# A change to a kernel

A Trainium2 kernel in Tile for eight cores. Each change is traced through the code before it is run; then its result is given, and at the end why.

## The inputs

From the reference program:

~~~python
kernel_name = 'mk_adj_resnorm_d4_adj_r2_e2d566'
~~~

The reference program's inputs, by name, type and shape, before any split over the cores:

~~~text
x: bfloat16 [4096, 128]
adj: bfloat16 [4096, 4096]
L0_gnn_W_in: bfloat16 [128, 128]
L0_gnn_W_out: bfloat16 [128, 128]
L1_gnn_t: bfloat16 [1]
L1_gnn_alpha: bfloat16 [1]
L1_gnn_W: bfloat16 [128, 128]
L1_gnn_b: bfloat16 [128]
L2_gnn_W0: bfloat16 [3, 128, 128]
L2_gnn_b0: bfloat16 [128]
L2_gnn_W1: bfloat16 [3, 128, 128]
L2_gnn_b1: bfloat16 [128]
L3_gnn_beta1: bfloat16 [1]
L3_gnn_beta2: bfloat16 [1]
~~~

## The kernel

This version passes the check below. Lines that stand in the diff are not repeated here, as marked.

~~~python
import heapq
from concourse import mybir
import concourse.bass as bass
from concourse.masks import make_identity
F32 = mybir.dt.float32
BF = mybir.dt.bfloat16
OP = mybir.AluOpType
ACT = mybir.ActivationFunctionType
AX = mybir.AxisListType
NC = 8
N = 4096
R = N // NC
H = 128
NT = R // 128
EPS = 1e-5
SHIFT = 20.0
BETA_MAX = 18.0
PIECE = 0.53
LAND = {2: 1.8, 3: 2.6}
def input_shard_spec():
    return {"adj": (("core_a", "core_b", "hbm"), None)}
def kernel(tc, ins, outs):
    nc = tc.nc
    with tc.sbuf_pool(name="persist", bufs=1) as sb, tc.sbuf_pool(name="work", bufs=4) as wk, \
            tc.psum_pool(name="psum", bufs=1) as ps:
# ... lines 26 to 42 stand in the diff
    adj, x = ins["adj"], ins["x"]
    ve, ac, pe, gp = nc.vector, nc.scalar, nc.tensor, nc.gpsimd
    def acc(name, dt=F32, w=512):
        return ps.tile([128, w], dt, name=name, tag="acc", bufs=4)
    def pq_(name, dt=F32, w=512):
        return psq.tile([128, w], dt, name=name, tag="pq", bufs=3)
    def tp_(name, dt=BF, w=512):
        return psq.tile([128, w], dt, name=name, tag="tp", bufs=1)
    A2 = [sb.tile([128, 2, NT, R], BF, name=f"A{q}") for q in range(NT)]
    A = [A2[c // 2][:, c % 2] for c in range(NC)]
    AT = sb.tile([128, NT, NC, R], BF, name="AT")
    X0 = sb.tile([128, NC, NT, H], BF, name="X0")
    xo = sb.tile([128, NT, H], BF, name="xo")
    ident = sb.tile([128, 128], BF, name="ident")
    make_identity(nc, ident[:])
    for c in range(NC):
        if c == 1:
            pid = nc.sync.partition_id()
            nc.sync.dma_start(out=xo[:], in_=x[bass.ds(pid * R, R), :].rearrange("(p t) f -> p t f", t=NT))
        if c == 0:
            for u in range(0, NT, 2):
                nc.sync.dma_start(out=A[0][:, u:u + 2, :],
                                  in_=adj[:, 0:R].rearrange("(p t) j -> p t j", t=NT)[:, u:u + 2, :])
            continue
        if c == NC - 2:
            nc.sync.dma_start(out=X0[:], in_=x.rearrange("(c p t) f -> p c t f", c=NC, t=NT))
        nc.sync.dma_start(out=A[c],
                          in_=adj[:, c * R:(c + 1) * R].rearrange("(p t) j -> p t j", t=NT))
    def wload(name, ap):
        w = sb.tile([128, H], BF, name=name)
        nc.sync.dma_start(out=w[:], in_=ap)
        return w
    Win = wload("Win", ins["L0_gnn_W_in"][:, :])
    Wout = wload("Wout", ins["L0_gnn_W_out"][:, :])
    W1n = wload("W1n", ins["L1_gnn_W"][:, :])
    sc = sb.tile([128, 3], BF, name="sc")
    for i, nm in enumerate(["L1_gnn_alpha", "L3_gnn_beta1", "L3_gnn_beta2"]):
        nc.sync.dma_start(out=sc[:, i:i + 1], in_=ins[nm][:].unsqueeze(0).to_broadcast([128, 1]))
    b1bc = wload("b1bc", ins["L1_gnn_b"][:].unsqueeze(0).to_broadcast([128, H]))
# ... lines 82 to 92 stand in the diff
        return [sb.tile([128, NC, 258], BF, name=f"{name}{q}") for q in range(NT)]
    ga, gb_, gc = (gbuf(n) for n in ("ga", "gb", "gc"))
    G1, G2, GT, GH, GT2 = ([g[:, :, 0:H] for g in l] for l in (ga, gb_, gc, ga, gb_))
    GA = [[g[:] for g in l] for l in (gc, ga)]
    FO = [g[:, :, 0:2 * H].rearrange("p c (t f) -> p c t f", t=2) for g in gb_[:2]]
    PA = sb.tile([128, NC, R + 8], BF, name="PA")
    RA = sb.tile([128, NC, R + 8], BF, name="RA")
    nsem = 1 + 4 * 8
    with tc.collective(replica_groups=[list(range(NC))],
                       shared_outs=[g[:] for g in ga + gb_ + gc + [RA]], sems=nsem) as cc:
        semi = iter(cc.sems)
        link = [cc, semi]
        line = Line()
        arrive = {}
        def send(dst, src, key=None):
            if key is not None:
                arrive[key] = line.now + LAND[len(key[0])]
            cc, semi = link
            s = next(semi)
            inc = cc.remote_dma_broadcast_einops(dst, src, remote_sem=s, repeat="R p f -> S p R f")
            cc.wait_inc(s, inc, acquire=[dst])
        rs = sb.tile([128, NT, NC], F32, name="rs")
        with tc.manual_schedule(engines={mybir.EngineType.PE, mybir.EngineType.DVE, mybir.EngineType.Activation}):
            warm = acc("warm")
            for _ in range(16):
                pe.matmul(warm[:, 0:128], lhsT=ident[:], rhs=ident[:], start=True, stop=True)
            yps = {}
            def l0_mm(it, c):
                if it not in yps:
                    yps[it] = acc(f"yp{it}")
                for q in range(NT):
                    pe.matmul(yps[it][:, 0:128], lhsT=X0[:, c, q, :], rhs=AT[:, q, c, it * 128:(it + 1) * 128],
                              start=(q, c) == (0, 0), stop=(q, c) == (NT - 1, NC - 1))
            for c in range(NC):
                if c == NC - 1:
                    for k in range(NC - 1):
                        l0_mm(0, k)
                pts = [(tp_ if t == 3 else pq_)(f"pt{c}_{t}", BF) for t in range(NT)]
                if c == 0:
                    for t in range(NT):
                        for it in range(2):
                            pe.transpose(pts[t][:, it * 128:(it + 1) * 128], A[c][:, it, t:R:NT], ident[:])
                for t in range(NT):
                    pt = pts[t]
                    for it in range(2 if c == 0 else 0, NT):
                        pe.transpose(pt[:, it * 128:(it + 1) * 128], A[c][:, it, t:R:NT], ident[:])
                    csl = PA[:, c, R + 2 * t:R + 2 * t + 2].bitcast(F32)
                    if t % 2:
                        ac.activation(AT[:, t, c, :], pt[:], ACT.Copy, accum_out=csl)
                    else:
                        ve.tensor_scalar(AT[:, t, c, :], pt[:], 1.0, None, op0=OP.mult, op1=OP.add, accum_out=csl)
                pp = acc(f"pp{c}")
                for it in range(NT):
                    pe.matmul(pp[:], lhsT=xo[:, it, :], rhs=A[c][:, it, :], start=it == 0, stop=it == NT - 1)
                ac.activation(PA[:, c, 0:R], pp[:], ACT.Copy)
                for t in range(NT):
                    junk = wk.tile([128, R], BF, name="junk", bufs=2)
                    ve.tensor_scalar(junk[:], A[c][:, t, :], 1.0, None, op0=OP.mult, op1=OP.add,
                                     accum_out=rs[:, t, c:c + 1])
        s = next(semi)
        inc = cc.remote_dma_broadcast_einops(RA[:], PA[:], remote_sem=s, rearrange="R p S f -> S p R f")
        cc.wait_inc(s, inc, acquire=[RA[:]])
        scf = sb.tile([128, 3], F32, name="scf")
        ve.tensor_copy(out=scf[:], in_=sc[:])
        alpha = scf[:, 0:1]
        om_alpha = sb.tile([128, 1], F32, name="om_alpha")
        ve.tensor_scalar(om_alpha[:], alpha, -1.0, 1.0, op0=OP.mult, op1=OP.add)
        deg = sb.tile([128, NT], F32, name="deg")
        ve.tensor_reduce(deg[:], rs[:], axis=AX.X, op=OP.add)
        def guarded_recip(dst, d, cmp, tag):
            z = wk.tile([128, NT], F32, name=f"z{tag}")
            ve.tensor_scalar(z[:], d, 0.0, None, op0=cmp)
            u = wk.tile([128, NT], F32, name=f"u{tag}")
            if cmp == OP.is_le:
                ve.scalar_tensor_tensor(u[:], d, 0.0, z[:], op0=OP.max, op1=OP.add)
            else:
                ve.tensor_tensor(u[:], d, z[:], op=OP.add)
            ve.reciprocal(dst, u[:])
            return z
        rrow = sb.tile([128, NT], F32, name="rrow")
        guarded_recip(rrow[:], deg[:], OP.is_le, "r")
        inv1 = sb.tile([128, NT], F32, name="inv1")
        od = sb.tile([128, NT], F32, name="od")
        ve.tensor_scalar(od[:], deg[:], alpha, om_alpha[:], op0=OP.mult, op1=OP.add)
        z1 = guarded_recip(inv1[:], od[:], OP.is_equal, "o")
        ve.tensor_scalar(z1[:], z1[:], -1.0, 1.0, op0=OP.mult, op1=OP.add)
        ve.tensor_tensor(inv1[:], inv1[:], z1[:], op=OP.mult)
        cdeg = sb.tile([128, NT], F32, name="cdeg")
        ve.tensor_reduce(cdeg[:], RA[:, :, R:R + 8].bitcast(F32).rearrange("p r t -> p t r"), axis=AX.X, op=OP.add)
        rcol = sb.tile([128, NT], F32, name="rcol")
# ... lines 183 to 242 stand in the diff
            pq = {}
            while todo:
                pick = [(it, q) for it in todo for q in todo[it] if line.now >= arrive.get((key, q), 1e9)]
                if not pick:
                    yield 0.05
                    continue
                it, q = pick[0]
                first, last = len(todo[it]) == NT, len(todo[it]) == 1
# ... lines 251 to 326 stand in the diff
        gp.memset(epsrow[:, 0:1], 0.0)
        gp.memset(epsrow[:, 1:2], EPS)
        bh = sb.tile([128, 1], F32, name="bh")
        ve.tensor_scalar(bh[:], scf[:, 1:2], float(H) ** -0.5, None, op0=OP.mult)
        for l in range(2):
            gp.memset(XN[l][:, :, 256:258], 1.0)
# ... lines 333 to 378 stand in the diff
            line.add(masks(), 2.0)
            yield from cheb(0, G2, "G2", GT, "T1", X2T, tail_h)
            yield from cheb(1, GH, "GH", GT2, "T2", HhT, tail_x3)
            yield from attn((tail_a, tail_b))
        X4 = sb.tile([128, NT, H], BF, name="X4")
        scores = {}
        def score_bank():
            if not scores:
                ps2.__exit__(None, None, None)
                scores["ctx"] = tc.psum_pool(name="psum_scores", bufs=1, reuse_waits="tile")
                scores["pool"] = scores["ctx"].__enter__()
            return scores["pool"]
        def attn(tails):
            po, Ps, done = {}, {}, {}
# ... lines 393 to 399 stand in the diff
                    pe.matmul(s_[:, c, :], lhsT=GA[l][q][:, c, 0:128], rhs=XB[l][:, it, :], start=True, stop=True)
                return s_
            def soft(n, s_):
                l, it, q = groups[n]
                e = wk.tile([128, NC, 128], BF, name="e", bufs=3)
                P = wk.tile([128, NC, 128], BF, name="P", bufs=4)
# ... lines 406 to 417 stand in the diff
                k = count[l, it] = count.get((l, it), 0) + 1
                if k == 1:
                    po[l, it] = acc(f"po{l}_{it}")
                for c in range(NC):
# ... lines 422 to 428 stand in the diff
                n = len(groups)
                ready = [g for g in todo if may_score(*g)] if n - nv < 4 else []
# ... lines 431 to 489 stand in the diff
            if u == 1:
                nc.sync.dma_start(
                    out=outs[0].rearrange("(c p t) f -> p c t f", c=NC, t=NT)[:, :, 2 * h:2 * h + 2, :], in_=FO[h])
        E = mybir.EngineType
        with tc.manual_schedule(engines={E.PE, E.DVE, E.Activation, E.Pool}):
            line.add(l0_main())
            line.run()
        pss, ps3 = scores["pool"], scores["ctx"]
        big = sb.tile([1, 2], F32, name="big")
        ve.tensor_scalar(big[:], scf[0:1, 1:3], -1.0, None, op0=OP.mult)
        ve.tensor_tensor(big[:], big[:], scf[0:1, 1:3], op=OP.max)
        ve.tensor_tensor(big[:, 0:1], big[:, 0:1], big[:, 1:2], op=OP.max)
        flag = sb.tile([1, 1], mybir.dt.int32, name="flag")
        ve.tensor_scalar(flag[:], big[:, 0:1], BETA_MAX, None, op0=OP.is_gt)
    def row_max_attn(l, tail):
        S = AT[:, 0:2].rearrange("p q c i -> p (q c i)").bitcast(F32)
        P = X0[:].rearrange("p c t f -> p (c t f)")
        for it in range(NT):
            for g in range(NC):
                q, c = g // 2, 4 * (g % 2)
                s_ = acc("rs")
                pe.matmul(s_[:], lhsT=XN[l][:, it, 0:128], rhs=GA[l][q][:, c:c + 4, 0:128], start=True, stop=True)
                mt = pss.tile([128, 4, 128], BF, name="mt", tag="s", bufs=2)
                for k in range(4):
                    pe.transpose(mt[:, k, :], A[g][:, k, it * 128:(it + 1) * 128], ident[:])
                sg = S[:, g * R:(g + 1) * R]
                m = wk.tile([128, R], F32, name="P", bufs=4)
                ve.tensor_scalar(m[:], mt[:].rearrange("p k i -> p (k i)"), 0.5, None, op0=OP.is_gt)
                ve.scalar_tensor_tensor(sg, s_[:], scf[:, 1 + l:2 + l], m[:], op0=OP.mult, op1=OP.mult)
                ve.tensor_scalar(m[:], m[:], 1e9, -1e9, op0=OP.mult, op1=OP.add)
                ve.tensor_tensor(sg, sg, m[:], op=OP.add)
            nmx = wk.tile([128, 1], F32, name="ss")
            ve.tensor_reduce(nmx[:], S, axis=AX.X, op=OP.max)
            ve.tensor_scalar(nmx[:], nmx[:], -1.0, None, op0=OP.mult)
            ac.activation(P, S, ACT.Exp, bias=nmx[:])
            po = acc("rpo")
            for g in range(NC):
                q, c = g // 2, 4 * (g % 2)
                pt = pss.tile([128, R], BF, name="rpt", tag="s", bufs=2)
                for k in range(4):
                    j = g * R + k * 128
                    pe.transpose(pt[:, k * 128:(k + 1) * 128], P[:, j:j + 128], ident[:])
                ve.tensor_copy(out=PA[:, g, 0:R], in_=pt[:])
# ... lines 533 to 541 stand in the diff
        with tc.collective(replica_groups=[list(range(NC))], shared_outs=[g[:] for g in ga + gb_[:2]], sems=8) as cc2:
            link[:] = [cc2, iter(cc2.sems)]
            row_max_attn(0, tail_a)
            row_max_attn(1, tail_b)
    ps3.__exit__(None, None, None)
~~~

## The check

Each version is built for the chip and then run in the instruction-level simulator with its race detector on. The run must end, and the outputs must be finite and agree with the reference within bounds. A version can fail by a data race, a semaphore race, a deadlock, NaN or inf, wrong values, a read of memory that it has not written, or a refusal by the build. The simulator fills memory that was never written with NaN and refuses most reads of bytes that still belong to an earlier tile. Tile gives a tile its slot at its first write; tiles of one tag take their slots in the order in which the code first writes them, while other ready work may be reordered; a deadlock over slots is found when the kernel is built.

## Change 1, to the kernel above

~~~diff
--- before.py
+++ after.py
@@ -26,17 +26,39 @@
         _body(tc, nc, ins, outs, sb, wk, ps)
 class Line:
     def __init__(self):
-        self.now, self.n, self.heap = 0.0, 0, []
+        self.now, self.n, self.heap, self.free = 0.0, 0, [], {}
+    def push(self, gen, at, rank=1, want=None, n=None):
+        if n is None:
+            self.n += 1
+            n = self.n
+        heapq.heappush(self.heap, (at, rank, n, gen, want))
     def add(self, gen, after=0.0):
-        self.n += 1
-        heapq.heappush(self.heap, (self.now + after, self.n, gen))
+        self.push(gen, self.now + after)
     def run(self):
         while self.heap:
-            self.now, _, gen = heapq.heappop(self.heap)
+            self.now, rank, n, gen, want = heapq.heappop(self.heap)
+            if want:
+                free = self.free.get(want[0], 0.0)
+                if free > self.now + 1e-6:
+                    self.push(gen, free, rank, want, n)
+                    continue
+                self.free[want[0]] = self.now + want[1]
             try:
-                self.add(gen, next(gen))
+                step = next(gen)
             except StopIteration:
-                pass
+                continue
+            if isinstance(step, tuple):
+                self.push(gen, self.now, step[2], step[:2])
+            else:
+                self.push(gen, self.now + step)
+def on(engine, hop):
+    def run(us, issue, wait=True, rank=0):
+        yield (engine, us, rank)
+        issue()
+        if wait:
+            yield us + hop
+    return run
+V, S, T, G = on("V", 0.14), on("S", 0.16), on("T", 0.17), on("G", 0.22)
 def _body(tc, nc, ins, outs, sb, wk, ps):
     ps2 = tc.psum_pool(name="psum_small", bufs=1)
     psq = ps2.__enter__()
@@ -82,11 +104,12 @@
     Wc = [[wload(f"Wc{l}{k}", ins[f"L2_gnn_W{l}"][k, :, :]) for k in range(3)] for l in range(2)]
     cb = []
     for l in range(2):
-        t = sb.tile([1, H], BF, name=f"cb{l}")
-        nc.sync.dma_start(out=t[:], in_=ins[f"L2_gnn_b{l}"][:].unsqueeze(0))
+        t = sb.tile([128, H], BF, name=f"cb{l}")
+        gp.memset(t[:], 0.0)
+        nc.sync.dma_start(out=t[0:1, :], in_=ins[f"L2_gnn_b{l}"][:].unsqueeze(0))
         cb.append(t)
-    onesrow = sb.tile([1, 128], BF, name="onesrow")
-    ve.memset(onesrow[:], 1.0)
+    ones = sb.tile([128, 128], BF, name="ones")
+    gp.memset(ones[:], 1.0)
     mhalf = sb.tile([128, 2], F32, name="mhalf")
     gp.memset(mhalf[:], -0.5)
     def gbuf(name):
@@ -183,60 +206,52 @@
         guarded_recip(rcol[:], cdeg[:], OP.is_le, "c")
         def ln_stats(v, mv):
             st = wk.tile([128, 6], F32, name="st")
-            ve.bn_stats(st[:], v)
-            yield 0.33
-            ve.bn_aggr(mv, st[:])
-            yield 0.2
+            yield from V(0.2, lambda: ve.bn_stats(st[:], v))
+            yield from V(0.08, lambda: ve.bn_aggr(mv, st[:]))
         def layernorm(v, dst):
             mv = wk.tile([128, 2], F32, name="mv")
             yield from ln_stats(v, mv[:])
             va = wk.tile([128, 1], F32, name="va")
-            ve.tensor_scalar(va[:], mv[:, 1:2], EPS, None, op0=OP.add)
-            yield 0.2
+            yield from V(0.07, lambda: ve.tensor_scalar(va[:], mv[:, 1:2], EPS, None, op0=OP.add))
             rstd = wk.tile([128, 1], F32, name="rstd")
-            gp.tensor_tensor(rstd[:], va[:], mhalf[:, 0:1], op=OP.pow)
-            yield 0.7
-            ve.tensor_scalar(dst, v, mv[:, 0:1], rstd[:], op0=OP.subtract, op1=OP.mult)
-            yield 0.3
-        def transposed(dst, src, scale=None, bank=None):
-            p = tp_("tp", BF, 128)[:, 0:128] if bank is None else bank[:, 256:320].bitcast(BF)
-            pe.transpose(p, src, ident[:])
-            if scale is None:
-                ac.activation(dst, p, ACT.Copy)
-            else:
-                ac.activation(dst, p, ACT.Copy, scale=scale)
+            yield from G(0.51, lambda: gp.tensor_tensor(rstd[:], va[:], mhalf[:, 0:1], op=OP.pow))
+            yield from V(0.26, lambda: ve.tensor_scalar(dst, v, mv[:, 0:1], rstd[:], op0=OP.subtract, op1=OP.mult))
+        def transposed(dst, src, scale=None):
+            p = tp_("tp", BF, 128)[:, 0:128]
+            yield from T(0.07, lambda: pe.transpose(p, src, ident[:]))
+            kw = {} if scale is None else {"scale": scale}
+            yield from S(0.2, lambda: ac.activation(dst, p, ACT.Copy, **kw))
         X1 = sb.tile([128, NT, H], BF, name="X1")
         X1T = sb.tile([128, NT, 128], BF, name="X1T")
         W1T = sb.tile([128, H], BF, name="W1T")
         def l0_main():
+            line.add(transposed(W1T[:], W1n[:]))
             for it in range(NT):
                 for c in range(NC - 1 if it == 0 else 0, NC):
-                    l0_mm(it, c)
-                    yield PIECE / 2
-                line.add(l0_tail(it, yps[it]), 0.15)
+                    yield from T(PIECE / 2, lambda: l0_mm(it, c), False, 1)
+                line.add(l0_tail(it, yps[it]), PIECE / 2 + 0.17)
             yield from main()
         def l0_tail(it, yp):
             yT = wk.tile([128, 128], BF, name="yT")
-            ac.activation(yT[:], yp[:, 0:128], ACT.Copy)
-            yield 0.5
+            yield from S(0.25, lambda: ac.activation(yT[:], yp[:, 0:128], ACT.Copy))
             p1 = pq_("p1")
-            pe.matmul(p1[:, 0:128], lhsT=yT[:], rhs=Win[:], start=True, stop=True)
-            yield 0.3
+            yield from T(0.07, lambda: pe.matmul(p1[:, 0:128], lhsT=yT[:], rhs=Win[:], start=True, stop=True))
             v = wk.tile([128, H], F32, name="v0")
-            ve.scalar_tensor_tensor(v[:], p1[:, 0:128], rrow[:, it:it + 1], xo[:, it, :], op0=OP.mult, op1=OP.add)
+            yield from V(0.26, lambda: ve.scalar_tensor_tensor(v[:], p1[:, 0:128], rrow[:, it:it + 1], xo[:, it, :],
+                                                               op0=OP.mult, op1=OP.add), False)
             while line.now < 4.0:
-                yield 0.2
+                yield 0.1
             p2 = pq_("p2")
-            for r in range(NC):
-                pe.matmul(p2[:, 0:128], lhsT=RA[:, r, it:R:NT], rhs=Wout[:], start=r == 0, stop=r == NC - 1)
-            yield 0.7
+            def out_side():
+                for r in range(NC):
+                    pe.matmul(p2[:, 0:128], lhsT=RA[:, r, it:R:NT], rhs=Wout[:], start=r == 0, stop=r == NC - 1)
+            yield from T(0.55, out_side)
             v2 = wk.tile([128, H], F32, name="v2")
-            ve.scalar_tensor_tensor(v2[:], p2[:, 0:128], rcol[:, it:it + 1], v[:], op0=OP.mult, op1=OP.add)
-            yield 0.3
+            yield from V(0.26, lambda: ve.scalar_tensor_tensor(v2[:], p2[:, 0:128], rcol[:, it:it + 1], v[:],
+                                                               op0=OP.mult, op1=OP.add))
             yield from layernorm(v2[:], X1[:, it, :])
             send(G1[it], X1[:, it, :], ("G1", it))
-            transposed(X1T[:, it, :], X1[:, it, :], om_alpha[:])
-        transposed(W1T[:], W1n[:])
+            yield from transposed(X1T[:, it, :], X1[:, it, :], om_alpha[:])
         def prod(G, key, tag, feat_major, emit, pre=None):
             p = [acc(f"{tag}{it}") for it in range(NT)]
             todo = {it: list(range(NT)) for it in range(NT)}
@@ -251,76 +266,65 @@
                 todo[it].remove(q)
                 if last and pre:
                     pq[it] = pq_("pq")[:, 0:128]
-                    pre(it, pq[it])
-                for c in range(NC):
-                    a = AT[:, q, c, it * 128:(it + 1) * 128]
-                    g = G[q][:, c, :]
-                    pe.matmul(p[it][:, 0:128], lhsT=g if feat_major else a, rhs=a if feat_major else g,
-                              start=first and c == 0, stop=last and c == NC - 1)
-                    if c % 4 == 3:
-                        yield PIECE / 2
+                    yield from T(0.14, lambda: pre(it, pq[it]), False, 1)
+                def some(cs):
+                    for c in cs:
+                        a = AT[:, q, c, it * 128:(it + 1) * 128]
+                        g = G[q][:, c, :]
+                        pe.matmul(p[it][:, 0:128], lhsT=g if feat_major else a, rhs=a if feat_major else g,
+                                  start=first and c == 0, stop=last and c == NC - 1)
+                for c in range(0, NC, 4):
+                    yield from T(PIECE / 2, lambda: some(range(c, c + 4)), False, 1)
                 if last:
                     del todo[it]
-                    line.add(emit(it, p[it], pq.get(it)), 0.18)
+                    line.add(emit(it, p[it], pq.get(it)), PIECE / 2 + 0.17)
+                else:
+                    yield PIECE / 2 - 0.1
         X2 = sb.tile([128, NT, H], BF, name="X2")
         X2T = sb.tile([128, NT, 128], BF, name="X2T")
         def pre1(it, pq):
             pe.matmul(pq, lhsT=X1T[:, it, :], rhs=W1T[:], start=True, stop=False)
         def emit1(it, p, pq):
             y = wk.tile([128, 128], BF, name="y1")
-            ve.tensor_scalar(y[:], p[:, 0:128], alpha, None, op0=OP.mult)
-            yield 0.33
-            pe.matmul(pq, lhsT=y[:], rhs=W1T[:], start=False, stop=True)
-            yield 0.26
+            yield from S(0.25, lambda: ac.activation(y[:], p[:, 0:128], ACT.Copy, scale=alpha))
+            yield from T(0.07, lambda: pe.matmul(pq, lhsT=y[:], rhs=W1T[:], start=False, stop=True))
             v = wk.tile([128, H], F32, name="v0")
-            ve.scalar_tensor_tensor(v[:], pq, inv1[:, it:it + 1], b1bc[:], op0=OP.mult, op1=OP.add)
-            yield 0.33
+            yield from V(0.26, lambda: ve.scalar_tensor_tensor(v[:], pq, inv1[:, it:it + 1], b1bc[:],
+                                                               op0=OP.mult, op1=OP.add))
             v2 = wk.tile([128, H], F32, name="v2")
-            ve.scalar_tensor_tensor(v2[:], v[:], 0.0, X1[:, it, :], op0=OP.max, op1=OP.add)
-            yield 0.33
+            yield from V(0.2, lambda: ve.scalar_tensor_tensor(v2[:], v[:], 0.0, X1[:, it, :], op0=OP.max, op1=OP.add))
             yield from layernorm(v2[:], X2[:, it, :])
             send(G2[it], X2[:, it, :], ("G2", it))
-            yield 0.2
-            transposed(X2T[:, it, :], X2[:, it, :])
+            yield from transposed(X2T[:, it, :], X2[:, it, :])
         Hh = sb.tile([128, NT, H], BF, name="Hh")
         HhT = sb.tile([128, NT, 128], BF, name="HhT")
         def cheb(l, Gin, kin, Gt, kt, xT, tail):
             T1 = sb.tile([128, NT, H], BF, name=f"T1_{l}")
             T1T = sb.tile([128, NT, 128], BF, name=f"T1T_{l}")
             def emit_a(it, p, _):
-                ve.tensor_copy(out=T1[:, it, :], in_=p[:, 0:128])
-                yield 0.25
+                yield from V(0.26, lambda: ve.tensor_copy(out=T1[:, it, :], in_=p[:, 0:128]))
                 send(Gt[it], T1[:, it, :], (kt, it))
-                yield 0.2
-                transposed(T1T[:, it, :], T1[:, it, :])
+                yield from transposed(T1T[:, it, :], T1[:, it, :])
             def pre_b(it, pq):
-                pe.matmul(pq, lhsT=onesrow[:], rhs=cb[l][:], start=True, stop=False)
+                pe.matmul(pq, lhsT=ones[:], rhs=cb[l][:], start=True, stop=False)
                 pe.matmul(pq, lhsT=xT[:, it, :], rhs=Wc[l][0][:], start=False, stop=False)
                 pe.matmul(pq, lhsT=T1T[:, it, :], rhs=Wc[l][1][:], start=False, stop=False)
             def emit_b(it, p, pq):
                 t2 = wk.tile([128, 128], BF, name="t2")
-                ve.scalar_tensor_tensor(t2[:], p[:, 0:128], 2.0, xT[:, it, :], op0=OP.mult, op1=OP.subtract)
-                yield 0.33
-                pe.matmul(pq, lhsT=t2[:], rhs=Wc[l][2][:], start=False, stop=True)
-                yield 0.26
-                m = wk.tile([128, H], F32, name="em")
-                ac.activation(m[:], pq, ACT.Relu, scale=-1.0)
-                yield 0.3
+                yield from V(0.26, lambda: ve.scalar_tensor_tensor(t2[:], p[:, 0:128], 2.0, xT[:, it, :],
+                                                                   op0=OP.mult, op1=OP.subtract))
+                yield from T(0.07, lambda: pe.matmul(pq, lhsT=t2[:], rhs=Wc[l][2][:], start=False, stop=True))
                 e = wk.tile([128, H], F32, name="ee")
-                ac.activation(e[:], m[:], ACT.Exp, scale=-1.0)
-                yield 0.01
+                yield from S(0.25, lambda: ac.activation(e[:], pq, ACT.Exp), False)
                 yield from tail(it, pq, e, p)
             yield from prod(Gin, kin, f"ca{l}_", False, emit_a)
             yield from prod(Gt, kt, f"cb{l}_", True, emit_b, pre_b)
         def tail_h(it, pq, e, p):
             r = wk.tile([128, H], F32, name="er")
-            ve.tensor_scalar(r[:], pq, 0.0, -1.0, op0=OP.max, op1=OP.add)
-            yield 0.41
-            ve.tensor_tensor(Hh[:, it, :], e[:], r[:], op=OP.add)
-            yield 0.25
+            yield from V(0.26, lambda: ve.tensor_scalar(r[:], pq, 0.0, -1.0, op0=OP.max, op1=OP.add))
+            yield from V(0.25, lambda: ve.scalar_tensor_tensor(Hh[:, it, :], e[:], 1.0, r[:], op0=OP.min, op1=OP.add))
             send(GH[it], Hh[:, it, :], ("GH", it))
-            yield 0.2
-            transposed(HhT[:, it, :], Hh[:, it, :])
+            yield from transposed(HhT[:, it, :], Hh[:, it, :])
         XN = [sb.tile([128, NT, 258], BF, name=f"XN{l}") for l in range(2)]
         XB = [sb.tile([128, NT, 128], BF, name=f"XB{l}") for l in range(2)]
         epsrow = sb.tile([128, 2], F32, name="epsrow")
@@ -333,46 +337,44 @@
         mine = {}
         def attn_send(l, it, xn, bank):
             p = bank[:, 256:320].bitcast(BF)
-            pe.transpose(p, xn, ident[:])
-            yield 0.25
-            ac.activation(XN[l][:, it, 0:128], p, ACT.Copy, scale=float(H) ** -0.5 if l == 0 else 1.0)
-            yield 0.3
+            yield from T(0.07, lambda: pe.transpose(p, xn, ident[:]))
+            yield from S(0.2, lambda: ac.activation(XN[l][:, it, 0:128], p, ACT.Copy,
+                                                    scale=float(H) ** -0.5 if l == 0 else 1.0), l == 1)
+            if l == 0:
+                yield from S(0.2, lambda: ac.activation(XB[l][:, it, :], p, ACT.Copy, scale=bh[:]), False)
+            else:
+                yield from V(0.17, lambda: ve.tensor_scalar(XB[l][:, it, :], XN[l][:, it, 0:128], scf[:, 2:3], None,
+                                                            op0=OP.mult), False)
             send(GA[l][it], XN[l][:, it, :], (f"GA{l}", it))
-            if l == 0:
-                ac.activation(XB[l][:, it, :], p, ACT.Copy, scale=bh[:])
-            else:
-                ve.tensor_scalar(XB[l][:, it, :], XN[l][:, it, 0:128], scf[:, 2:3], None, op0=OP.mult)
             mine[l, it] = line.now + 0.3
         def tail_x3(it, pq, e, p):
             r = wk.tile([128, H], F32, name="er")
-            ve.scalar_tensor_tensor(r[:], pq, 0.0, X2[:, it, :], op0=OP.max, op1=OP.add)
-            yield 0.41
+            yield from V(0.26, lambda: ve.scalar_tensor_tensor(r[:], pq, 0.0, X2[:, it, :], op0=OP.max, op1=OP.add))
             v = wk.tile([128, H], F32, name="v2")
-            ve.tensor_tensor(v[:], r[:], e[:], op=OP.add)
-            yield 0.33
+            yield from V(0.2, lambda: ve.scalar_tensor_tensor(v[:], e[:], 1.0, r[:], op0=OP.min, op1=OP.add))
             mv = wk.tile([128, 2], F32, name="mv")
             yield from ln_stats(v[:], mv[:])
             ab = wk.tile([128, 2], F32, name="ab")
-            ve.scalar_tensor_tensor(ab[:], mv[:, 1:2].to_broadcast([128, 2]), 1e-24 * EPS / H, epsrow[:],
-                                    op0=OP.max, op1=OP.add)
-            yield 0.2
+            yield from V(0.07, lambda: ve.scalar_tensor_tensor(ab[:], mv[:, 1:2].to_broadcast([128, 2]),
+                                                               1e-24 * EPS / H, epsrow[:], op0=OP.max, op1=OP.add))
             rs2 = wk.tile([128, 2], F32, name="rs2")
-            gp.tensor_tensor(rs2[:], ab[:], mhalf[:], op=OP.pow)
-            yield 0.85
+            yield from G(0.51, lambda: gp.tensor_tensor(rs2[:, 0:1], ab[:, 0:1], mhalf[:, 0:1], op=OP.pow))
+            line.add(x3_norm(it, v, mv, ab, rs2))
             xn = wk.tile([128, H], BF, name="xn")
-            ve.tensor_scalar(xn[:], v[:], mv[:, 0:1], rs2[:, 0:1], op0=OP.subtract, op1=OP.mult)
-            nb = wk.tile([128, 1], F32, name="nb")
-            ve.tensor_scalar(nb[:], mv[:, 0:1], rs2[:, 1:2], -1.0, op0=OP.mult, op1=OP.mult)
-            yield 0.25
-            ac.activation(XN[0][:, it, 128:256], v[:], ACT.Identity, bias=nb[:], scale=rs2[:, 1:2])
-            yield 0.05
+            yield from V(0.26, lambda: ve.tensor_scalar(xn[:], v[:], mv[:, 0:1], rs2[:, 0:1], op0=OP.subtract,
+                                                        op1=OP.mult))
             yield from attn_send(0, it, xn[:], p)
+        def x3_norm(it, v, mv, ab, rs2):
+            yield from G(0.51, lambda: gp.tensor_tensor(rs2[:, 1:2], ab[:, 1:2], mhalf[:, 0:1], op=OP.pow))
+            yield from V(0.26, lambda: ve.tensor_scalar(XN[0][:, it, 128:256], v[:], mv[:, 0:1], rs2[:, 1:2],
+                                                        op0=OP.subtract, op1=OP.mult), False)
         def masks():
             for g in range(NC):
                 q, c = g // 2, 4 * (g % 2)
                 for u in range(0, 4, 2):
-                    ve.tensor_scalar(A[g][:, u:u + 2, :], AT[:, q, c + u:c + u + 2, :], 0.0, 1e-30,
-                                     op0=OP.is_gt, op1=OP.max)
+                    yield from V(0.35, lambda: ve.tensor_scalar(
+                        A[g][:, u:u + 2, :], AT[:, q, c + u:c + u + 2, :], 0.0, 1e-30, op0=OP.is_gt, op1=OP.max),
+                        False, 2)
                     yield 1.1
         def main():
             yield from prod(G1, "G1", "a1_", True, emit1, pre1)
@@ -393,7 +395,6 @@
             todo = [(l, it, q) for l in range(2) for it in range(NT) for q in range(NT)]
             total, groups = len(todo), []
             count = {}
-            act_free = 0.0
             def score(l, it, q):
                 s_ = score_bank().tile([128, NC, 128], F32, name="s", tag="s", bufs=2)
                 for c in range(NC):
@@ -406,12 +407,15 @@
                 parts = 2 if n >= total - 2 else 1
                 for u in range(parts):
                     k = slice(NC // parts * u, NC // parts * (u + 1))
-                    ac.activation(e[:, k, :], s_[:, k, :], ACT.Exp, bias=-SHIFT)
-                    yield 1.05 / parts
+                    yield from S(0.905 if parts == 1 else 0.48, lambda: ac.activation(
+                        e[:, k, :], s_[:, k, :], ACT.Exp, bias=-SHIFT), False, 1)
+                    if u == parts - 1:
+                        done[n] = line.now + 0.95 / parts
+                    yield 1.05 if parts == 1 else 0.63
                     b = slice(u, u + 1) if parts == 2 else slice(0, 2)
                     four = [t[:].rearrange("p (b k) i -> p b k i", b=2)[:, b] for t in (P, e)]
-                    ve.tensor_tensor(four[0], four[1], A2[q][:, b, :, 128 * it:128 * (it + 1)], op=OP.min)
-                yield 0.85 / parts
+                    yield from V(0.61 / parts, lambda: ve.tensor_tensor(
+                        four[0], four[1], A2[q][:, b, :, 128 * it:128 * (it + 1)], op=OP.min), u == parts - 1)
                 Ps[n] = P
             def pv(n):
                 l, it, q = groups[n]
@@ -422,7 +426,8 @@
                     pe.matmul(po[l, it][:, 0:129], lhsT=Ps[n][:, c, :], rhs=GA[l][q][:, c, 128:257],
                               start=k == 1 and c == 0, stop=k == NT and c == NC - 1)
             def may_score(l, it, q):
-                need = [mine.get((l, it), 1e9), arrive.get((f"GA{l}", q), 1e9), done.get(len(groups) - 2, 0.0)]
+                n = len(groups) - 2
+                need = [mine.get((l, it), 1e9), arrive.get((f"GA{l}", q), 1e9), done.get(n, 1e9) if n >= 0 else 0.0]
                 return line.now >= max(need)
             nv = 0
             while nv < total:
@@ -431,59 +436,48 @@
                 if ready:
                     todo.remove(ready[0])
                     groups.append(ready[0])
+                    yield ("T", PIECE, 1)
                     s_ = score(*ready[0])
-                    begin = max(act_free, line.now + 0.7)
-                    act_free = begin + 1.02
-                    done[n] = act_free
-                    line.add(soft(n, s_), begin - line.now)
+                    line.add(soft(n, s_), PIECE + 0.17)
                     yield PIECE
                 elif nv in Ps:
+                    yield ("T", PIECE, 1)
                     pv(nv)
                     l, it, q = groups[nv]
                     nv += 1
                     yield PIECE
                     if count[l, it] == NT:
-                        line.add(finish(l, it, po[l, it], tails[l]), 0.15)
+                        line.add(tails[l](it, po[l, it]), 0.17)
                 else:
                     yield 0.05
-        def finish(l, it, p, tail):
+        def leaky(p, rz):
+            y = wk.tile([128, H], F32, name="ya")
+            yield from V(0.07, lambda: ve.reciprocal(rz, p[:, 128:129]), False)
+            z = wk.tile([128, H], F32, name="yz")
+            yield from V(0.26, lambda: ve.tensor_scalar(z[:], p[:, 0:128], 0.3, None, op0=OP.mult))
+            yield from V(0.26, lambda: ve.tensor_tensor(y[:], z[:], p[:, 0:128], op=OP.max))
+            return y
+        def tail_a(it, p):
             rz = wk.tile([128, 1], F32, name="rz")
-            ve.reciprocal(rz[:], p[:, 128:129])
-            yield 0.2
-            yield from tail(it, p, rz[:])
-        def tail_a(it, p, rz):
-            dst = XN[1][:, it, 128:256]
-            y = wk.tile([128, H], F32, name="ya")
-            ve.tensor_scalar(y[:], p[:, 0:128], rz, None, op0=OP.mult)
-            yield 0.39
-            ve.scalar_tensor_tensor(dst, y[:], 0.3, y[:], op0=OP.mult, op1=OP.max)
-            yield 0.3
+            y = yield from leaky(p, rz[:])
+            yield from S(0.25, lambda: ac.activation(XN[1][:, it, 128:256], y[:], ACT.Copy, scale=rz[:]), False)
             sq = wk.tile([128, H], F32, name="sq")
-            ss = wk.tile([128, 1], F32, name="ss")
-            ac.activation(sq[:], dst, ACT.Square, accum_out=ss[:])
-            yield 0.5
-            ve.tensor_scalar(ss[:], ss[:], 1e-24, None, op0=OP.max)
-            yield 0.2
+            ss = wk.tile([128, 2], F32, name="ss")
+            yield from V(0.26, lambda: ve.scalar_tensor_tensor(sq[:], y[:], rz[:], y[:], op0=OP.mult, op1=OP.mult,
+                                                               accum_out=ss[:, 0:1]))
+            yield from V(0.07, lambda: ve.tensor_scalar(ss[:, 1:2], ss[:, 0:1], rz[:], 1e-24, op0=OP.mult,
+                                                        op1=OP.max))
             rn = wk.tile([128, 1], F32, name="rn")
-            gp.tensor_tensor(rn[:], ss[:], mhalf[:, 0:1], op=OP.pow)
-            yield 0.7
+            yield from G(0.51, lambda: gp.tensor_tensor(rn[:], ss[:, 1:2], mhalf[:, 0:1], op=OP.pow))
             xn = wk.tile([128, H], BF, name="xn")
-            ve.tensor_scalar(xn[:], dst, rn[:], None, op0=OP.mult)
-            yield 0.25
+            yield from V(0.26, lambda: ve.tensor_scalar(xn[:], y[:], rn[:], rz[:], op0=OP.mult, op1=OP.mult))
             yield from attn_send(1, it, xn[:], p)
-        def tail_b(it, p, rz):
-            h = wk.tile([128, H], F32, name="v0")
-            y = wk.tile([128, H], F32, name="ya")
-            if it == 3:
-                ac.activation(y[:], p[:, 0:128], ACT.Copy, scale=rz)
-            else:
-                ve.tensor_scalar(y[:], p[:, 0:128], rz, None, op0=OP.mult)
-            yield 0.25
-            ve.scalar_tensor_tensor(h[:], y[:], 0.3, y[:], op0=OP.mult, op1=OP.max)
-            yield 0.25
+        def tail_b(it, p):
+            rz = wk.tile([128, 1], F32, name="rz")
+            y = yield from leaky(p, rz[:])
             v2 = wk.tile([128, H], F32, name="v2")
-            ve.tensor_tensor(v2[:], h[:], XN[0][:, it, 128:256], op=OP.add)
-            yield 0.25
+            yield from V(0.2, lambda: ve.scalar_tensor_tensor(v2[:], y[:], rz[:], XN[0][:, it, 128:256],
+                                                              op0=OP.mult, op1=OP.add))
             yield from layernorm(v2[:], X4[:, it, :])
             h, u = divmod(it, 2)
             send(FO[h][:, :, u, :], X4[:, it, :])
@@ -533,9 +527,7 @@
                 for k in range(4):
                     pe.matmul(po[:, 0:129], lhsT=PA[:, g, k * 128:(k + 1) * 128], rhs=GA[l][q][:, c + k, 128:257],
                               start=g == 0 and k == 0, stop=g == 7 and k == 3)
-            rz = wk.tile([128, 1], F32, name="rz")
-            ve.reciprocal(rz[:], po[:, 128:129])
-            for _ in tail(it, po, rz[:]):
+            for _ in tail(it, po):
                 pass
     redo = nc.values_load(flag[0:1, 0:1], min_val=0, max_val=1)
     with tc.If(redo > 0):
~~~

### Trace

1. Hunks in order.
- `Line`: engine clock `free`, ranked heap entries `(at, rank, n, gen, want)`, helpers `V, S, T, G`.
- `cb` [1,H] becomes [128,H], zeroed, with row 0 loaded; `onesrow` becomes `ones` [128,128].
- `ln_stats`, `layernorm`, `transposed`, `l0_*`: the same ops behind engine requests; tags `tp`, `pq`.
- `prod`, `emit1`, `cheb`, `tail_h`: the same, except that the `alpha` scaling in `emit1` moves from VectorE to ScalarE and the Relu stage is replaced by `min(e,1)`.
- `attn_send`, `tail_x3`, new `x3_norm`: the writer of `XN[0][:, it, 128:256]` moves to a separate generator.
- `masks`, `soft`, `may_score`: requests; `done` is set at issue.
- `leaky`, `tail_a`, `tail_b`: normalisation by `rz` is postponed; `ss` becomes [128,2].
- `row_max_attn`: drops its own `rz`.

2. Heap and closures. Could two entries compare generators? `n` is new per push, and a deferred entry keeps an `n` that was popped first, so no tie reaches `gen`. The lambdas capture `it, c, k, four` late, but `issue()` runs while the owner is suspended in `yield from`, before its loop moves on. That closes it.

3. `cb`/`ones`. `ones.T @ cb` sums 128 rows, of which 127 are zero, so it gives the bias. The memset precedes the DMA in code on the same tile, and Tile orders write after write.

4. `tp`, bufs=1. Two `transposed` generators can now put both PE transposes before the first ACT copy. The second transpose waits for the first copy, which needs only the first transpose. S requests of one rank are served in request order, so the first copy precedes the second on ACT. No cycle.

5. Reads of `T1T`, `X1T` in `pre`. The last `q` for `it` requires all four arrivals, including its own, at send + 1.8 (`LAND[2]`). The transpose is requested right after the send and takes 0.24 before its S request, so its write is emitted first.

6. `pq`, bufs=3. `pre(3)` needs `pq[0]` back, whose reader needs PE's `t2` matmul. With pieces back to back, `pre(0)` is at 0, `pre(3)` at about 2.0, and the matmul of `it=0` at about 1.3, at rank 0. It precedes `pre(3)` on PE.

7. `s`, `e`, `P`. `may_score` demands `done[len(groups)-2]`, default 1e9, so a score is emitted after the Exp that frees its slot. `n - nv < 4` puts `pv(n-4)` before group `n`. Both rings hold.

8. Algebra. `max(0.3p, p)` times positive `rz` equals the old leaky value. `ss[:,1]` is `rz*rz*sum(y*y)`, floored, and `xn = y*rn*rz`. ELU: `min(exp(x),1) + max(x,0) - 1` is right. `leaky` reads one PSUM tensor per VectorE op, within the Trainium skill's PSUM page limit of one PSUM tensor input. Whether the builder accepts `accum_out` on `scalar_tensor_tensor` the Trainium skill does not say.

9. Who writes `XN[0][:, it, 128:256]` before `send(GA[l][it], XN[l][:, it, :], ...)`? The send reads all 258 columns. Columns 0:128 come from the ACT copy in `attn_send`, and 256:258 from `gp.memset(XN[l][:, :, 256:258], 1.0)`. Columns 128:256 now come only from `x3_norm`, queued by `line.add(x3_norm(it, v, mv, ab, rs2))`. Nothing makes `attn_send` wait for it; only model time decides which instruction is emitted first.

10. Uncontended case. Let t be the moment of `line.add`. Main path: `xn` on V at t, T at t+0.40, S at t+0.64 (`l == 1` is False, so no wait), second S at t+0.84 when S frees, then the send at t+0.84. `x3_norm`: G at t, V request at t+0.51+0.22 = t+0.73. The write leads by 0.11 only if G and V are idle.

11. Is G idle? Spacing first. L0 matmuls end about 2.1 apart (eight chunks of 0.265), so G1 arrives slowly and the first product likely ends with several `it` waiting on `q=3`, those finishing 0.67 apart (0.14 + 0.53). Close arrivals let the next product finish `it` by `it`, about 2 apart. If the pattern alternates, `cb1_`, which feeds `tail_x3`, ends with spacing near 0.67. Each `it` then wants about 1.6 of V, so V queues.

12. Running that queue from `emit_b(0)` at 0, with `emit_b(1..3)` at 0.67, 1.41, 2.15. `masks`, about 18 long, should be over.
- `t2` on V: 0, 0.67, 1.53, 2.25. `r`: 0.93, 1.79, 2.71, 3.25.
- `v`: 1.33, 2.51, 3.51, 3.86. `bn_stats`: 2.05, 3.05, 4.06, 4.33.
- `bn_aggr`: 2.97, 3.78, 4.53. `ab`: 3.71, 4.26, 4.99.
- First `pow`: `it=0` on G 3.92 to 4.43; `it=1` requests at 4.47 and holds G to 4.98.
- `it=0` resumes at 3.92 + 0.73 = 4.65, and `x3_norm(0)` asks for G then, so it gets 4.98. Its V request comes at 4.98 + 0.73 = 5.71.
- `xn(0)` on V 4.65, T 5.05, S 5.29, second S 5.49, send at 5.49.

On this assumed queue, the send is emitted at 5.49 and the write at 5.71 or later.

13. Could an error in the estimates rescue it? Escape needs G free within 0.11 of t for every `it`. On this queue the four tails ask for eight `pow` ops of 0.51 each, with the first three first ones roughly 0.5 to 0.7 apart, so a neighbour's `pow` regularly occupies G at t. `it=1` resumes at 5.20 while `x3_norm(0)` holds G to 5.49, so it is late too. S and T have little else to do there, so nothing delays the send.

14. Does Tile repair it? Tile derives order from code order: a send emitted before the write makes the write wait for the send (write after read), not the reverse. `XN[0]` is in `persist` with bufs=1, and no earlier printed line writes columns 128:256. On that queue the broadcast therefore carries never-written bytes, NaN in the simulator, into `GA[0][it]`, or its read of them is refused. No data race arises, since the accesses are ordered, the wrong way round.

15. Consequence. `pv` uses `rhs=GA[l][q][:, c, 128:257]`, so it would read those bytes for `po[0, *]`, then `tail_a` and the rest. On layer 1, columns 128:256 come from an ACT activation issued inside `tail_a` before `attn_send`, so that send is in order.

16. `ps2.__exit__` at the first score: GA0 lands 2.6 after the first send, at about 8.1, while the last `pq` read is at 3.25. No clash.

17. Ranking. The only fault found is the `XN[0]` send, on these estimates emitted ahead of `x3_norm`'s write. It follows from the code order that the model produces, not from hardware timing. The source is never-written memory, which the simulator fills with NaN. The forecast is failure by NaN; classing it as a never-written read is the near alternative, and `accum_out` is a minor build risk.

Verdict before the run: it produces NaN or inf (chance of passing: 14 in 100).

### Result

The version produced NaN or inf.

~~~text
concourse.bass_interp.WorkerFailure: Worker process crashed during simulation: 1 (exit code 1), 2 (exit code 1), 3 (exit code 1), 4 (exit code 1), 5 (exit code 1), 6 (exit code 1), 7 (exit code 1)
Worker 1 raised bass_rust.NonfiniteError: dt.float32@pq_1619_set:[[512, 128], [1, 128]]_acted has 3382 nonfinite elements, 20.64208984375%
(The other workers' errors are in this exception's `raised`, and on stderr.)
~~~

## Trying a fix

Worker 1 reports 3382 nonfinite elements of `pq_1619`'s float32 128 by 128 view, 20.64% of 16384. `_acted` points to an activation; the only printed one on a `pq` tile is `emit_b`'s Exp. The change made it `ac.activation(e[:], pq, ACT.Exp)`, dropping the Relu with `scale=-1.0`. Pre-activations above about 88.7 overflow float32, likely here; `OP.min` with 1.0 comes after the inf. Step 8 checked only the algebra. The exponent must be at most zero before Exp; ScalarE can do that inside `e`, sparing VectorE and a tile. Both tails share this line. This fault precedes `XN[0]`, so step 9's hazard is separate: nothing orders `x3_norm`'s write before the send. The send must wait until that write is issued; layer 1 already has that order.

~~~diff
--- before.py
+++ after.py
@@ -316,5 +316,6 @@
                 yield from T(0.07, lambda: pe.matmul(pq, lhsT=t2[:], rhs=Wc[l][2][:], start=False, stop=True))
                 e = wk.tile([128, H], F32, name="ee")
-                yield from S(0.25, lambda: ac.activation(e[:], pq, ACT.Exp), False)
+                yield from S(0.25, lambda: ac.activation(e[:], pq, ACT.Relu, scale=-1.0), False)
+                yield from S(0.25, lambda: ac.activation(e[:], e[:], ACT.Exp, scale=-1.0), False)
                 yield from tail(it, pq, e, p)
             yield from prod(Gin, kin, f"ca{l}_", False, emit_a)
@@ -336,4 +337,5 @@
             gp.memset(XN[l][:, :, 256:258], 1.0)
         mine = {}
+        normed = set()
         def attn_send(l, it, xn, bank):
             p = bank[:, 256:320].bitcast(BF)
@@ -346,4 +348,6 @@
                 yield from V(0.17, lambda: ve.tensor_scalar(XB[l][:, it, :], XN[l][:, it, 0:128], scf[:, 2:3], None,
                                                             op0=OP.mult), False)
+            while l == 0 and it not in normed:
+                yield 0.05
             send(GA[l][it], XN[l][:, it, :], (f"GA{l}", it))
             mine[l, it] = line.now + 0.3
@@ -369,4 +373,5 @@
             yield from V(0.26, lambda: ve.tensor_scalar(XN[0][:, it, 128:256], v[:], mv[:, 0:1], rs2[:, 1:2],
                                                         op0=OP.subtract, op1=OP.mult), False)
+            normed.add(it)
         def masks():
             for g in range(NC):
~~~

Exp now sees only values at or below zero, so its result lies between 0 and 1, and the later minimum with 1.0 changes nothing. The in-place step adds no tile. Each layer 0 send follows its `x3_norm` write, and the wait cannot stall, because that generator sits in the same heap and depends on no send. Remaining risks are the moved emission order around the PSUM rings and the meaning of `accum_out` in `tail_a`, which no run has yet confirmed. Chance of passing: 80 in 100.

The patched version passed the check.

The run confirms that with Relu before Exp the inf is gone; the patched version was not run on a chip. The patch removes the overflow and gives up the single-Exp stage; since the `min` already bounded the result, Relu changes no final value, and this part of the patch only quiets the check; the `OP.min` with 1.0 in both tails is now redundant and could go. The `normed` wait was not tested alone, so its need is not proven: the code of the change lacked that order, but no run shows that the send was emitted first. "The only printed one on a `pq` tile" holds for float32: at `t == 1`, `ac.activation(AT[:, t, c, :], pt[:], ...)` reads a BF tile of that tag. "Must be at most zero" is too strict: any upper bound from 0 to below about 88.7 serves.

## Why change 1 failed

The rule that decides is the check's own: an inf in an intermediate fails, even if the next use would bound it. Before the change the removed Relu stage protected these lines: it kept the argument `-m` at or below 0, so Exp stayed within 1.

The Trainium skill's ScalarE page says that exp overflows far positive, and gives +Inf for an input of +Inf; an inf or a large positive result would be taken to 1 by the `min`.

On a chip the inf would be clamped to 1 and do no harm; only the checker objects.

The trace in hindsight. The outcome was forecast rightly, but by another cause: steps 9 to 15 blame the `XN[0]` send, while the message names a `pq` tile, which is read before that send. That nothing in `attn_send` waits for `x3_norm` is true of the code. That the send is in fact emitted first rests on the estimates of steps 11 to 13, which no run bears out; the patched version adds a wait there and so cannot test them. "Therefore carries never-written bytes" in step 14 and their use for `po[0, *]` in step 15 are not shown.

Step 8, "`min(exp(x),1) + max(x,0) - 1` is right", holds for the final value only: the intermediate can overflow. Step 17, "The only fault found", therefore ranks the wrong one. The doubt of step 8 about `accum_out` on `scalar_tensor_tensor` is settled: the failing version got past the build with it, and the patched version passes with it.

To carry over. When a change replaces a clamp before Exp by a `min` after it, check the largest argument Exp can now receive, since this check rejects an inf in the intermediate even if the next instruction bounds it.
